# A change to a kernel

A Trainium2 kernel in Tile. Each change is traced through the code before it is run; then its result is given, and at the end why.

## The inputs

From the reference program:

~~~python
kernel_name = 'mk_adj_preln_d2_adj_512_76e627'
~~~

The reference program's inputs, by name, type and shape:

~~~text
x: float32 [4096, 512]
adj: float32 [4096, 4096]
L0_gnn_W: float32 [512, 512]
L1_gnn_weight: float32 [512, 512]
L1_gnn_bias: float32 [512]
L1_gnn_node_w: float32 [512, 1]
L1_gnn_edge_w: float32 [512, 512]
~~~

## The kernel

This version passes the check below. Parts that the changes do not touch are left out, as marked.

~~~python
# ... lines 1 to 5 stand in the diff
from concourse._compat import with_exitstack
from concourse.masks import make_identity
F32 = mybir.dt.float32
BF16 = mybir.dt.bfloat16
U32 = mybir.dt.uint32
I32 = mybir.dt.int32
AF = mybir.ActivationFunctionType
# ... lines 13 to 16 left out
P = 128
EPS = 1e-10
CLIP = 1.0 - 1e-7
LN_EPS = 1e-5
NEG_BIG = -9000000000000000.0
SEGMENTS = [0, 16, 8, 8, 7, 6, 6, 5] + [5] * 8 + [4] * 8 + [3] * 8
ROW_SLOTS = [0, 20, 14, 12, 11, 9, 9, 8, 8, 8, 6, 7, 6, 5, 5, 6, 5, 5, 5, 5, 5, 4, 5, 4] + [4] * 8
ROW_SUMS = 2
REST = 16
LIST_CAPS = (64, 24, 24, 24)
Z_MIN, Z_MAX = 1e-20, 1e30
# ... lines 28 to 33 stand in the diff
class RowMath:
    def __init__(self, nc, pool):
        self.nc, self.pool = nc, pool
    def tile(self, tag, T):
        W = T if T < 2 else -(-T // 8) * 8
        return self.pool.tile([P, W], F32, tag=f"{tag}{W}", name=tag)[:, :T]
# ... lines 40 to 85 left out
    def mul(self, a, b, T, tag="ml"):
# ... lines 87 to 89 left out
    def recip(self, a, T, tag="rc"):
# ... lines 91 to 106 left out
):
    nc = tc.nc
    N, D = x.shape
    NT = N // P
    DC = D // P
    T4 = 4
# ... lines 113 to 119 left out
    LAG = 2
    const = ctx.enter_context(tc.tile_pool(name="const", bufs=1))
# ... lines 122 to 127 left out
    def bank(tag, bufs):
        return psum.tile([P, CB], F32, tag=tag, name=tag, bufs=bufs)
# ... lines 130 to 169 left out
    with tc.tile_pool(name="ab", bufs=1) as ab:
        Y = [ab.tile([P, T2, D], F32, tag=f"Y{g}", name=f"Y{g}") for g in range(NT // T2)]
        G = [ab.tile([P, T2, 2], F32, tag=f"G{g}", name=f"G{g}") for g in range(NT // T2)]
        for g in range(NT // T2):
            xs = x_sb[g * T2 // T4][:, g * T2 % T4 : g * T2 % T4 + T2, :]
# ... lines 175 to 217 left out
        edge_sb = load_weight("w0", edge_w)
        weight_sb = load_weight("w1", weight)
        for g in range(NT // T2):
# ... lines 221 to 248 left out
            tm = ab.tile([P, T2, D], F32, tag="tm", name="tm", bufs=2)
# ... lines 250 to 278 left out
            xs = x_sb[g * T2 // T4][:, g * T2 % T4 : g * T2 % T4 + T2, :]
# ... lines 280 to 293 left out
            a = cd.tile([P, AB], F32, tag="adj", name="adj", bufs=6)
            nc.sync.dma_start(a, adj[r * P : (r + 1) * P, b * AB : (b + 1) * AB])
            adj_sb[r].append(a)
    with tc.tile_pool(name="c", bufs=1) as cp:
# ... lines 298 to 332 left out
        nc.scalar.activation(nexp, logit, AF.Exp, bias=ngm, accum_out=ls)
# ... lines 334 to 338 left out
    dp = ctx.enter_context(tc.tile_pool(name="d", bufs=1))
    bias_sb = dp.tile([P, D], F32, tag="bias", name="bias")
    nc.sync.dma_start(bias_sb, bias.partition_broadcast(P))
    e_sb, neg_max, zsum, acc, x1 = {}, {}, {}, {}, {}
# ... lines 343 to 349 left out
        ps = bank("mm", 4)
# ... lines 351 to 372 left out
    def attend(r, k):
        if k == 0:
            acc[r] = bank("sm", 2)
            x1[r] = dp.tile([P, D], F32, tag="x1", name="x1", bufs=2)
# ... lines 377 to 403 left out
    for r in range(NT):
# ... lines 405 to 407 left out
        for k in range(NCB + LAG):
            if r + 1 < NT and k < NCB:
                scores(r + 1, k)
            if k >= LAG:
                attend(r, k - LAG)
        finish(r)
@with_exitstack
def listed_path(
    ctx: ExitStack,
# ... lines 417 to 422 left out
    weight: bass.AP,
    bias: bass.AP,
# ... lines 425 to 427 left out
):
    nc = tc.nc
    N, D = x.shape
    NT = N // P
    DC = D // P
    T4 = 4
    T8 = 8
    NK = NT // T8
# ... lines 436 to 438 left out
    NS = ROW_SLOTS
    L1 = P // T8
    L2 = 2
    K2 = P // L2
    NW = N - P
    const = ctx.enter_context(tc.tile_pool(name="const", bufs=1))
    res = ctx.enter_context(tc.tile_pool(name="res", bufs=1))
    small = ctx.enter_context(tc.tile_pool(name="small", bufs=3))
    psum = ctx.enter_context(tc.tile_pool(name="psum", bufs=1, space=PSUM))
    dram = ctx.enter_context(tc.tile_pool(name="dram", bufs=1, space=DRAM))
    all_banks = [psum.tile([P, CB], F32, tag=f"bank{i}", name=f"bank{i}") for i in range(8)]
    dealt = {}
    def deal(**uses):
        for use, which in uses.items():
            dealt[use] = cycle([all_banks[i] for i in which])
    def bank(use):
        return next(dealt[use])
    deal(acc=(0, 1, 2), own=(3, 4), mm=(5,), end=(6, 7))
    rm = RowMath(nc, small)
    row_scalars, artanh_clipped, tanh, mul, recip = rm.tile, rm.artanh_clipped, rm.tanh, rm.mul, rm.recip
    W16 = 2 * T8
    def rsqrt(v, T, plus=0.0, low=None):
        w = row_scalars("rs_w", T)
        if low is None:
# ... lines 463 to 468 left out
        nc.vector.tensor_scalar(guess, half, -1.0, float(0x5F3759DF), ALU.mult, ALU.add)
        y = guess.bitcast(F32)
        for _ in range(3):
# ... lines 472 to 487 left out
    ends_of = {n: segment_ends(n, P, N) for n in sorted(set(SEGMENTS)) if n}
    starts = const.tile([P, 8 * sum(ends_of)], F32, tag="starts", name="starts")
    start_of, o = {}, 0
    for n, ends in ends_of.items():
        for i, c in enumerate([P] + ends[:-1]):
            nc.gpsimd.memset(starts[:, o + 8 * i : o + 8 * i + 8], float(P * (N - c)))
# ... lines 494 to 499 left out
    nc.vector.tensor_scalar(past, row_col, 1.0 / P, float(N), ALU.mult, ALU.add)
# ... lines 501 to 508 left out
    share = const.tile([P, K2], F32, tag="share", name="share")
# ... lines 510 to 517 left out
    over = const.tile([P, 4 * NT], F32, tag="over", name="over")
# ... lines 519 to 525 left out
    diag = const.tile([P, NT], F32, tag="diag", name="diag")
    nc.gpsimd.memset(diag[:, 0:1], 0.0)
    neg_e = const.tile([P, NT], F32, tag="neg_e", name="neg_e")
    y_end = const.tile([P, NT, 2], F32, tag="y_end", name="y_end")
# ... lines 530 to 534 left out
    g_off = [sum(NS[:t]) for t in range(NT + 1)]
# ... lines 536 to 541 left out
    vals_c = const.tile([P, NT], F32, tag="vals_c", name="vals_c")
# ... lines 543 to 552 left out
    ends = const.tile([P, NT, 2], F32, tag="ends", name="ends")
# ... lines 554 to 564 left out
    x1_dram = dram.tile([N, D], F32, tag="x1", name="x1")
# ... lines 566 to 569 left out
    def layernorm_relu(dst, xs):
        T = len(xs)
# ... lines 572 to 576 left out
        rstd, _ = rsqrt(mv[:, :T, 1], T, plus=LN_EPS)
# ... lines 578 to 605 left out
    class Ring:
        def __init__(self, rows):
            self.rows, self.next = rows, 0
        def take(self, n):
            if self.next + n > self.rows.shape[1]:
                self.next = 0
            self.next += n
            return self.rows[:, self.next - n : self.next, :]
    s_stack, a_stack = ExitStack(), ExitStack()
    s_pool = s_stack.enter_context(tc.tile_pool(name="s", bufs=1, side="right"))
    m_stack = ExitStack()
    mp = m_stack.enter_context(tc.tile_pool(name="m", bufs=1))
    m_sb = mp.tile([P, DC, D], F32, tag="m", name="m")
    rows_y = Ring(mp.tile([P, 12, YP], F32, tag="yg", name="yg"))
    a_pool = a_stack.enter_context(tc.tile_pool(name="a", bufs=1))
    ML = T8 * L2
    spread = s_pool.tile([ML, ML, K2], F32, tag="spread", name="spread")
    nc.scalar.copy(
        spread, ident[:ML, :ML].rearrange("p (m o) -> p m o", o=1).to_broadcast([ML, ML, K2])
    )
    CW = 8 * max(max(SEGMENTS[:T8]), T4 * max(SEGMENTS[T8:]))
# ... lines 627 to 629 left out
    rest_w = [REST] + [SEGMENTS[b * T8] * 8 for b in range(1, NK)]
    rest_dram = [dram.tile([T8 * P, w], F32, tag=f"rest{b}", name="rest") for b, w in enumerate(rest_w)]
    def scratch(tag, n, bufs=1, dt=F32):
        return s_pool.tile([P, CW], dt, tag=tag, name=tag, bufs=bufs)[:, :n]
    def count_positive(a):
        rows = a.shape[0]
        junk = s_pool.tile([P, CB], F32, tag="junk_l", name="junk", bufs=1)[:rows, : a.shape[1]]
        nc.vector.scalar_tensor_tensor(junk, a, 0.0, a, ALU.is_gt, ALU.bypass, accum_out=count_over()[:rows])
    def scan(t, cv, ci):
        ends = ends_of[SEGMENTS[t]]
        parts = parts_of_row[SEGMENTS[t]]
        s = 0
        for i, (c0, c1) in enumerate(zip(parts, parts[1:])):
            a = s_pool.tile([P, AW], F32, tag="adj", name="adj", bufs=3)[:, : c1 - c0]
            nc.sync.dma_start(a, adj[t * P : (t + 1) * P, c0:c1])
            junk = s_pool.tile([P, AW], BF16, tag="junk_s", name="junk", bufs=1)[:, : c1 - c0]
            nc.scalar.activation(
                junk, a, AF.Relu, scale=-1.0, accum_out=negative[:, 2 * t + i : 2 * t + i + 1]
            )
            c = c0
            while c < c1:
# ... lines 651 to 656 stand in the diff
        runs = []
        for t in tiles:
            if runs and NS[runs[-1][0]] == NS[t]:
                runs[-1][1] += 1
            else:
                runs.append([t, 1])
        return runs
    def slot_runs(tiles, W):
        for t0, T in alike(tiles):
            m = max(d for d in (1, 2, 4) if d * NS[t0] * W <= VW)
            for t in range(t0, t0 + T, m):
                yield t, min(m, t0 + T - t)
    def scan_unit(tiles):
        t0, T = tiles[0], len(tiles)
        n, K = SEGMENTS[t0], max(NS[t] for t in tiles)
        W = n * 8
# ... lines 673 to 680 stand in the diff
        nc.vector.scalar_tensor_tensor(
            by_tile(key), by_tile(ci), -float(P), start_of[n].to_broadcast([P, T, W]), ALU.mult, ALU.add
        )
        nc.vector.scalar_tensor_tensor(key, cv, 0.0, key, ALU.is_gt, ALU.mult)
        flat = lambda a: a.rearrange("p (s e) -> p s e", e=8)
        junk = flat(scratch("junk_u", T * W))
        last = flat(cv)[:, :, 7]
        nc.vector.scalar_tensor_tensor(junk[:, :, 0], last, 0.0, last, ALU.is_gt, ALU.bypass, accum_out=count_over())
        same = flat(scratch("same", T * W))[:, :, :7]
# ... lines 690 to 693 left out
        own = scratch("same", T * W)
        nc.vector.tensor_tensor(by_tile(own), by_tile(key), one_each(own_key[:, t0 : t0 + T], W), ALU.is_equal)
        junk = scratch("junk_u", T * W)
        nc.vector.tensor_mul(junk, own, cv)
# ... lines 698 to 704 stand in the diff
        for i in range(T):
            k = by_tile(key)[:, i, :]
            for r in range(R):
                best = top[:, (i * R + r) * 8 : (i * R + r + 1) * 8]
                nc.vector.max(out=best, in_=k)
                if r < R - 1:
                    left = scratch("left", W, 2)
# ... lines 712 to 714 left out
        if far:
            rest = by_tile(scratch("rest", T * W, 2))
        else:
            rest = top[:, :, K : K + REST]
            count_positive(top[:, 0, K + REST - 1 : K + REST])
        for t1, n in alike(tiles):
            K, ts = NS[t1], slice(t1 - t0, t1 - t0 + n)
            nc.vector.tensor_scalar(
                idx[:, g_off[t1] : g_off[t1 + n]].rearrange("p (t k) -> p t k", k=K),
                top[:, ts, :K],
# ... lines 725 to 729 left out
            if far:
                kth = top[:, ts, K - 1 : K].to_broadcast([P, n, W])
                nc.vector.tensor_tensor(rest[:, ts, :], by_tile(key)[:, ts, :], kth, ALU.is_lt)
        if far:
            nc.vector.tensor_mul(rest, rest, by_tile(key))
        o = t0 % T8 * P
# ... lines 736 to 742 stand in the diff
                pairs = s_pool.tile([P, VW], F32, tag="pairs", name="pairs", bufs=1)[:, : m * K * W]
                pairs = pairs.rearrange("p (t k w) -> p t k w", t=m, k=K)
                over_k = lambda a: by_tile(a)[:, i : i + m, :].rearrange("p t (o w) -> p t o w", o=1).to_broadcast(
                    [P, m, K, W]
                )
                over_w = top[:, i : i + m, :K].rearrange("p t (k o) -> p t k o", o=1).to_broadcast([P, m, K, W])
                nc.vector.tensor_tensor(pairs, over_k(key), over_w, ALU.is_equal)
                nc.vector.tensor_mul(pairs, pairs, over_k(cv))
# ... lines 751 to 757 stand in the diff
                junk = s_pool.tile([P, 8 * max(SEGMENTS)], F32, tag="junk_v", name="junk", bufs=1)[:, :W]
                nc.vector.scalar_tensor_tensor(
# ... lines 760 to 766 stand in the diff
                vals[:, g_off[t1] : g_off[t1 + n]].rearrange("p (t k) -> p t k", t=n),
# ... lines 768 to 790 stand in the diff
        k1 = s_pool.tile([P, CB], F32, tag="k1", name="k1", bufs=1)[:, : T8 * W]
        lo = 0 if b else L1
# ... lines 793 to 799 stand in the diff
        q = L1 // L2
        ps = bank("mm")
        for i in range(q):
# ... lines 803 to 808 stand in the diff
        for t in range(T8):
            nc.tensor.matmul(
                ps[:, t * K2 : (t + 1) * K2],
                spread[:, t * L2 : (t + 1) * L2, :].rearrange("p m k -> p (m k)"),
                lst2,
                start=True,
# ... lines 815 to 820 stand in the diff
            ps.rearrange("p (g k) -> p g k", k=K2),
            share.rearrange("p (o k) -> p o k", o=1).to_broadcast([P, T8, K2]),
        )
# ... lines 824 to 830 stand in the diff
        cu = part("cu", U32)
        nc.vector.tensor_scalar(cu, ku, 7, None, ALU.logical_shift_right)
        nc.vector.tensor_scalar(idx_c[:, ts], cu, -1.0, float(N), ALU.mult, ALU.add)
# ... lines 834 to 836 left out
        row = part("row", F32)
        nc.vector.tensor_add(row, row_f[:, ts], row_0[:, ts])
        nc.vector.scalar_tensor_tensor(idx_v[:, ts], idx_c[:, ts], float(N), row, ALU.mult, ALU.add)
# ... lines 840 to 863 stand in the diff
        return oh
    def diagonal(pool, weight):
        d = pool.tile([P, P], F32, tag="dg", name="dg", bufs=5)
        nc.scalar.activation(d, ident, AF.Copy, scale=weight)
        return d
    w0_sb = a_pool.tile([P, DC, D], F32, tag="w0", name="w0")
    nc.sync.dma_start(w0_sb, w0.rearrange("(c p) f -> p c f", p=P))
    def first_tile_block(pool, tiles):
        n = len(tiles)
        a0 = pool.tile([P, T4, P], F32, tag="a0", name="a0", bufs=2)[:, :n, :]
        nc.sync.dma_start(
            a0, adj_t[tiles[0] * P : (tiles[-1] + 1) * P, 0:P].rearrange("(t p) i -> p t i", p=P)
# ... lines 876 to 878 left out
    def midpoint_inputs(k):
        y, sums = ys[k], sums_of[k]
        both, rec = norm(sums, 2 * T8)
        xn, mn, mss = both[:, :T8], both[:, T8:], sums[:, T8:]
# ... lines 883 to 889 stand in the diff
        gam = mul(mul(mss, sl, T8), sl, T8, "Xss")
        nc.vector.tensor_scalar(gam, gam, -1.0, 1.0, ALU.mult, ALU.add)
        nc.vector.reciprocal(gam, gam)
        gm = row_scalars("gm", T8)
        nc.vector.tensor_scalar(gm, gam, 2.0, 1e-15, ALU.mult, ALU.max)
        nc.vector.tensor_scalar(y[:, :, D], gm, -1.0, None, ALU.add)
        nc.vector.tensor_scalar(y_end[:, k * T8 : (k + 1) * T8, 0], gm, -1.0, None, ALU.add)
        sg = mul(sl, gm, T8, "sg")
        for t in range(T8):
            nc.scalar.activation(y[:, t, :D], y[:, t, :D], AF.Copy, scale=sg[:, t : t + 1])
            if t % T4 == T4 - 1:
                q = k * T8 // T4 + t // T4
                nc.scalar.dma_start(quad_rows(y_dram, q), y[:, t + 1 - T4 : t + 1, :])
        if k == 0:
            nc.scalar.copy(y0, y[:, 0, :YD])
        a0 = [first_tile_block(a_pool, range(4 * q, 4 * q + 4)) for q in (2 * k, 2 * k + 1)]
        ps, pe = bank("acc"), bank("end")
        for cols, o in ((slice(0, D), ps), (slice(D, YD), pe[:, :2])):
            for t in range(T8):
# ... lines 909 to 925 stand in the diff
                nc.tensor.matmul(
# ... lines 927 to 947 stand in the diff
                ys[k] = a_pool.tile([P, T8, YP], F32, tag="y", name="y", bufs=2)
                nc.gpsimd.memset(ys[k][:, :, D + 1 :], 1.0)
                sums_of[k] = row_scalars("sums", 2 * T8)
            y, sums = ys[k], sums_of[k]
            hT = a_pool.tile([P, DC, T4 * P], F32, tag="hT", name="hT", bufs=1)
            transposed(hT, xs[q], T4)
            for t in range(T4):
                r = i * T4 + t
                junk = a_pool.tile([P, D], F32, tag="junk", name="junk", bufs=1)
                nc.scalar.activation(junk, xs[q][:, t, :], AF.Square, accum_out=sums[:, r : r + 1])
                ps = bank("acc")
                for c in range(DC):
                    nc.tensor.matmul(
                        ps, hT[:, c, t * P : (t + 1) * P], w0_sb[:, c, :], start=(c == 0), stop=(c == DC - 1)
                    )
# ... lines 963 to 985 stand in the diff
        )
    a_stack.close()
    b_stack = ExitStack()
    deal(acc=(0, 1), own=(2, 3, 4))
# ... lines 990 to 1002 stand in the diff
            for k in range(n):
# ... lines 1004 to 1020 stand in the diff
        pair = row_scalars("ends", 2 * T)
        den_in, alpha = pair[:, :T], pair[:, T:]
        o = 0
        for tiles, part in parts:
            n, r = part.shape[1], slice(tiles[0], tiles[-1] + 1)
            if tiles[0]:
                slots = slice(g_off[r.start], g_off[r.stop])
                nc.vector.tensor_mul(gam_of[:, slots], gam_of[:, slots], vals[:, slots])
                for t0, T0 in alike(range(r.start, r.stop)):
                    nc.vector.tensor_reduce(
                        den_in[:, o + t0 - r.start : o + t0 - r.start + T0],
                        gam_of[:, g_off[t0] : g_off[t0 + T0]].rearrange("p (t k) -> p t k", t=T0),
# ... lines 1033 to 1035 left out
                nc.vector.tensor_add(den_in[:, o : o + n], den_in[:, o : o + n], ends[:, r, 0])
                nc.vector.tensor_add(alpha[:, o : o + n], alpha_of[:, r], ends[:, r, 1])
            else:
                nc.vector.tensor_copy(den_in[:, o : o + n], ends[:, r, 0])
                nc.vector.tensor_copy(alpha[:, o : o + n], ends[:, r, 1])
            o += n
        raw = row_scalars("raw", T)
        for t in range(T):
            junk = bp.tile([P, D], F32, tag="junk_a", name="junk", bufs=1)
            nc.scalar.activation(junk, tm[t][:, :D], AF.Square, accum_out=raw[:, t : t + 1])
        sgn = row_scalars("sgn", T)
        nc.vector.tensor_scalar(sgn, den_in, 0.0, 2.0, ALU.is_ge, ALU.mult)
        den = row_scalars("den", T)
        nc.vector.tensor_scalar(den, den_in, -1.0, EPS, ALU.mult, ALU.max)
        nc.vector.tensor_max(den, den, den_in)
# ... lines 1051 to 1057 stand in the diff
        nc.vector.tensor_scalar(om, sq, -1.0, 1.0, ALU.mult, ALU.add)
        nc.vector.tensor_scalar(om, om, EPS, None, ALU.max)
        root, _ = norm(pair, 2 * T)
# ... lines 1061 to 1068 left out
        ls = mul(mul(mul(v, ra, T), recip(an, T), T), rd, T, "ls")
        us = row_scalars("us", T)
        for t in range(T):
# ... lines 1072 to 1081 stand in the diff
        nc.gpsimd.memset(r, 0.0)
    def attention_inputs(tiles, xs, scale):
        T, t0 = len(tiles), tiles[0]
        rows = slice(t0 * P, (t0 + T) * P)
        x1 = []
        for t in range(T):
            r = t0 + t
            xr = bp.tile([P, D], F32, tag="xr", name="xr", bufs=4)
            nc.scalar.dma_start(xr, tile_rows(x, r))
            nc.vector.scalar_tensor_tensor(xr, xs[:, t, :D], scale[:, t : t + 1], xr, ALU.mult, ALU.add)
            nc.sync.dma_start(tile_rows(x1_dram, r), xr)
            x1.append(xr)
# ... lines 1094 to 1100 stand in the diff
            r = t0 + t
            junk = bp.tile([P, D], F32, tag="junk_d", name="junk", bufs=1)
            nc.vector.scalar_tensor_tensor(
# ... lines 1104 to 1107 left out
        before = None
        for t in range(T):
            r = t0 + t
            ps = bank("own")
            for c in range(DC):
                nc.tensor.matmul(
                    ps, hT[:, c, t * P : (t + 1) * P], m_sb[:, c, :], start=(c == 0), stop=(c == DC - 1)
# ... lines 1115 to 1119 left out
            junk = bp.tile([P, D], F32, tag="junk_d", name="junk", bufs=1)
            nc.vector.scalar_tensor_tensor(
                junk, h[:, t, :D], 1.0, nw, ALU.mult, ALU.mult, accum_out=logit[:, r : r + 1]
            )
# ... lines 1124 to 1130 stand in the diff
        ps = bank("own")
        for c in range(DC):
            nc.tensor.matmul(
                ps[:, :n], gT0[:, c, :], hT[:, c, :n], start=(c == 0), stop=(c == DC - 1 and t0 == 0),
                skip_group_check=True,
            )
        p = bp.tile([P, CB], F32, tag="junk", name="p0", bufs=2)
        nc.scalar.activation(p[:, :n], ps[:, :n], AF.Exp, bias=neg_e[:, 0:1])
# ... lines 1139 to 1145 stand in the diff
        w = bp.tile([P, CB], F32, tag="junk", name="w0_", bufs=2)
        nc.vector.tensor_mul(w[:, :n], m[:, :n], a0)
        acc = bank("own")
        for t in range(T):
# ... lines 1150 to 1156 stand in the diff
        nT = bank("mm")
        nc.tensor.transpose(nT[:T, :P], neg_e[:, t0 : t0 + T], ident)
        by_row = bp.tile([P, CB], F32, tag="junk", name="by_row", bufs=2).rearrange("p (t i) -> p t i", i=P)
# ... lines 1160 to 1164 left out
            ps[:, :n], ones4[:T, :], by_row.rearrange("p t i -> p (t i)"), start=False, stop=True,
            skip_group_check=True,
# ... lines 1167 to 1173 stand in the diff
        nc.vector.tensor_mul(hub_rows, m[:, :n], hub_rows)
        zp = bank("own")
        for t in range(T):
# ... lines 1177 to 1236 stand in the diff
    nc.vector.tensor_scalar(tiny, vpos_c, TINY, None, ALU.is_ge)
    nc.vector.scalar_tensor_tensor(tiny, vpos_c, 0.0, tiny, ALU.is_gt, ALU.subtract, accum_out=count_over())
    nc.vector.tensor_scalar(vrec, vpos_c, TINY, None, ALU.max)
    nc.vector.reciprocal(vrec, vrec)
    nc.vector.scalar_tensor_tensor(z_hub, diag, 0.0, z_hub, ALU.is_gt, ALU.add)
    own_w = const.tile([P, NT], F32, tag="own_w", name="own_w")
    nc.vector.tensor_scalar(own_w, diag, 0.0, None, ALU.max)
    deal(acc=(0, 1, 5), mm=(2, 3, 4))
    dealt["own"] = dealt["mm"]
    b_stack.close()
    m_stack.close()
# ... lines 1248 to 1255 stand in the diff
    of = [{} for _ in range(NT)]
    up = [31, 27, 19, 15, 11, 7, 5, 3, 1]
    seq = up + [t for t in range(1, NT) if t not in up]
    seq.insert(NT - 3, 0)
    assert sorted(seq) == list(range(NT))
    AHEAD = 2
    taken, done = 0, 0
    def loads(n):
        nonlocal taken
        t, own = seq[n], of[n]
        own["x1"] = rows_own["x1"][n % 5]
        if t:
            for k, m, table in (("g_own", 3, g_dram), ("h_own", 4, h_dram)):
                own[k] = rows_own[k][n % m]
                nc.sync.dma_start(own[k], tile_rows(table, t)[:, :D])
        nc.sync.dma_start(own["x1"], tile_rows(x1_dram, t))
        if not t:
            return
        own["hg"] = []
        own["gg"] = rows_g[n % len(rows_g)]
        for k in range(NS[t] + 1):
            if k == min(NS[t], 3):
                gather(own["gg"], g_dram[:, :], idx_row[:, t : t + 1], last_row)
            while taken - done >= len(rows_h):
                yield
            own["hg"].append(rows_h[taken % len(rows_h)])
            taken += 1
            i = idx[:, g_off[t] + k : g_off[t] + k + 1] if k < NS[t] else idx_c[:, t : t + 1]
            gather(own["hg"][k], h_dram[:, :], i, last_row)
    class Loader:
        def __init__(self):
            self.n, self.it = 0, loads(0)
        def run(self, last):
            while self.n <= min(last, NT - 1):
                if next(self.it, True) is None:
                    return
                self.n += 1
                if self.n < NT:
                    self.it = loads(self.n)
            assert self.n > min(last, NT - 1)
    loader = Loader()
    def products(n):
        t, own = seq[n], of[n]
        K = NS[t]
        e = own["e"] = dp.tile([P, max(NS) + 1], F32, tag="e", name="e", bufs=3)[:, : K + 1]
        for k in range(K + 1):
            other = own["g_own"] if k < K else own["gg"][:, :D]
            junk = dp.tile([P, D], F32, tag="junk", name="junk", bufs=1)
            assert k < len(own["hg"])
# ... lines 1305 to 1308 left out
    def exponentials(n):
        t, own = seq[n], of[n]
        K, e = NS[t], own["e"]
# ... lines 1312 to 1316 left out
    def entries(n):
        t, own = seq[n], of[n]
        K, e, u = NS[t], own["e"], own["u"]
# ... lines 1320 to 1326 left out
        for k in range(ROW_SUMS):
            nc.vector.scalar_tensor_tensor(u, own["hg"][k], e[:, k : k + 1], u, ALU.mult, ALU.add)
    def sums(n):
        nonlocal done
        t, own = seq[n], of[n]
        K = NS[t]
        ps, pe = own["sums"] = bank("acc"), bank("end")
        nc.tensor.matmul(ps, hub[:, t * P : (t + 1) * P], h0[:, :D], start=True, stop=False)
        done += ROW_SUMS
        for k in range(ROW_SUMS, K):
            nc.tensor.matmul(ps, diagonal(dp, own["e"][:, k : k + 1]), own["hg"][k], start=False, stop=False)
            done += 1
            yield
        nc.tensor.matmul(ps, own["oh"], own["hg"][K], start=False, stop=True)
        nc.tensor.matmul(pe[:, 0:1], own["oh"], vrec[:, t : t + 1], start=True, stop=True)
        done += 1
    def first_sums(n):
        zcol = dp.tile([P, P], F32, tag="zc", name="zc", bufs=1)
        nc.vector.tensor_reduce(zcol, z0.rearrange("p (g i) -> p i g", i=P), AX.X, ALU.add)
        zps = bank("end")
        nc.tensor.matmul(zps[:, 0:1], zcol, ones, start=True, stop=True)
        of[n]["sums"] = None, zps
        of[n]["u"] = u0
    def joined(n):
        t, own = seq[n], of[n]
        ps, pe = own["sums"]
# ... lines 1353 to 1362 left out
    def transposed_sums(n):
        own = of[n]
        own["uT"] = dp.tile([P, DC, P], F32, tag="uT", name="uT", bufs=3)
        chunks_transposed(own["uT"], own["u"])
    def last_product(n):
        own = of[n]
        ps = own["ps"] = bank("mm")
        for c in range(DC):
            nc.tensor.matmul(ps, own["uT"][:, c, :], weight_sb[:, c, :], start=(c == 0), stop=(c == DC - 1))
        o = own["x1"]
        nc.vector.tensor_add(o, o, bias_sb)
    def rows_out(n):
        own = of[n]
        o = own["x1"]
# ... lines 1377 to 1383 stand in the diff
    lm = row_scalars("lm", 1)
    nc.vector.tensor_reduce(lm, logit, AX.X, ALU.max)
# ... lines 1386 to 1390 left out
    nexp = row_scalars("nexp", NT)
    nc.scalar.activation(nexp, logit, AF.Exp, bias=ngm, accum_out=ls)
# ... lines 1393 to 1399 stand in the diff
            nc.scalar.memzero(r)
    loader.run(AHEAD - 1)
    for n in range(-1, NT + 2):
# ... lines 1403 to 1409 left out
        if has(n) and seq[n]:
            todo.append(sums(n))
        if has(n + 1) and seq[n + 1]:
            todo.append(products(n + 1))
        step = 0
        while todo or step <= 3:
            if step == 3 and has(n - 2):
                rows_out(n - 2)
            for it in list(todo):
                if next(it, True):
                    todo.remove(it)
# ... lines 1421 to 1430 left out
    by_hand.close()
# ... lines 1432 to 1438 left out
    nc.vector.tensor_scalar(bad, gsum, float(NT), None, ALU.is_lt)
    ov = row_scalars("ov", 1)
    nc.vector.tensor_reduce(ov, over, AX.X, ALU.add)
# ... lines 1442 to 1444 left out
    ps = bank("mm")
# ... lines 1446 to 1457 left out
def kernel(x, adj, L0_gnn_W, L1_gnn_weight, L1_gnn_bias, L1_gnn_node_w, L1_gnn_edge_w):
# ... lines 1459 to 1461 left out
    adj = _np.asarray(adj)
# ... lines 1463 to 1474 left out
    for name, a in ins.items():
        a = _np.ascontiguousarray(a)
        arrays[f"in_{name}_dram"] = a
        args.append(nc.dram_tensor(f"in_{name}_dram", a.shape, mybir.dt.from_np(a.dtype), kind="ExternalInput").ap())
    shape, dtype = _OUT
    args.append(nc.dram_tensor("out_dram", shape, mybir.dt.from_np(_np.dtype(dtype)), kind="ExternalOutput").ap())
# ... lines 1481 to 1484 left out
~~~

## The check

Each version is built for the chip and then run in the instruction-level simulator with its race detector on. The run must end, and the outputs must be finite and agree with the reference within bounds. A version can fail by a data race, a semaphore race, a deadlock, NaN or inf, wrong values, a read of memory that it has not written, or a refusal by the build. The simulator fills memory that was never written with NaN and refuses most reads of bytes that still belong to an earlier tile. Tile gives a tile its slot at its first write; tiles of one tag take their slots in the order in which the code first writes them, while other ready work may be reordered; a deadlock over slots is found when the kernel is built. The race detector takes semaphore waits and drains, with what follows from them, as order. Queue order serves between TensorE's matmuls and transposes, except in the row-tile case below; on another engine it does not order a compute instruction's write after an earlier compute instruction's read, whatever the distance. It also counts as data races, when nothing orders them, two engines on one PSUM bank and 32-partition quadrant, reads included; two matmuls from different row tiles of one tiling mode into one bank and quadrant; and two Pool instructions in which different Q7 cores both read or both write the same 16 partitions, the cores being counted from each operand's start partition. A wait on an engine's compute instruction covers its earlier compute instructions. Most reads of SBUF or PSUM bytes last written under another tensor's name are refused, padding included.

## Change 1, to the kernel above

~~~diff
--- before.py
+++ after.py
@@ -1,5 +1,6 @@
-from itertools import chain, cycle
+from itertools import cycle
 from contextlib import ExitStack
+from typing import NamedTuple
 import concourse.bass as bass
 import concourse.tile as tile
 from concourse import bass_isa, mybir
@@ -28,6 +29,12 @@
 E_MAX = 80.0
 TINY = 1e-30
 ATANH_CLIP = 8.317766166719343
+class Did(NamedTuple):
+    vector: float
+    tensor: float = 0.0
+    wait: float = 0.0
+    pace: float = 0.0
+HELD = object()
 def segment_ends(n, first, last):
     a, b = first**0.5, last**0.5
     return [round((a + (b - a) * i / n) ** 2) for i in range(1, n)] + [last]
@@ -651,6 +658,7 @@
                 seg = a[:, c - c0 : ends[s] - c0]
                 nc.vector.max(out=cv[:, s, :], in_=seg)
                 nc.vector.max_index(ci[:, s, :], cv[:, s, :], seg)
+                yield Did(0.3 + 2.1e-3 * (ends[s] - c))
                 c = ends[s]
                 s += 1
     def alike(tiles):
@@ -673,8 +681,7 @@
         cv, ci = scratch("cv", T * W, 2), scratch("ci", T * W, 2, U32)
         for i, t in enumerate(tiles):
             o = slice(i * W, (i + 1) * W)
-            scan(t, *(a[:, o].rearrange("p (n e) -> p n e", e=8) for a in (cv, ci)))
-            yield
+            yield from scan(t, *(a[:, o].rearrange("p (n e) -> p n e", e=8) for a in (cv, ci)))
         key = scratch("key", T * W, 2)
         by_tile = lambda a: a.rearrange("p (t w) -> p t w", w=W)
         one_each = lambda a, w: a.rearrange("p (t o) -> p t o", o=1).to_broadcast([P, T, w])
@@ -698,7 +705,7 @@
         nc.vector.tensor_reduce(diag[:, t0 : t0 + T], by_tile(junk), AX.X, ALU.add)
         nc.vector.tensor_sub(cv, cv, junk)
         nc.vector.scalar_tensor_tensor(key, own, 0.0, key, ALU.is_equal, ALU.mult)
-        yield
+        yield Did(3.0)
         far = t0 >= T8
         R = -(-K // 8) if far else -(-(K + REST) // 8)
         top = s_pool.tile([P, 48], F32, tag="top", name="top", bufs=2)[:, : T * R * 8]
@@ -736,7 +743,7 @@
         nc.sync.dma_start(
             rest_dram[t0 // T8][o : o + T * P, :].rearrange("(t p) w -> p t w", p=P), rest
         )
-        yield
+        yield Did(2.0)
         if far:
             for t1, m in slot_runs(tiles, W):
                 i, j, K = t1 - t0, g_off[t1], NS[t1]
@@ -751,7 +758,7 @@
                 nc.vector.tensor_reduce(
                     vals[:, j : j + m * K].rearrange("p (t k) -> p t k", k=K), pairs, AX.X, ALU.add
                 )
-                yield
+                yield Did(0.3 + 3.2e-3 * m * K * W)
         else:
             for k in range(K):
                 j = g_off[t0] + k
@@ -760,7 +767,7 @@
                     junk, key, top[:, 0, k : k + 1], cv, ALU.is_equal, ALU.mult, accum_out=vals[:, j : j + 1]
                 )
                 if k % 4 == 3:
-                    yield
+                    yield Did(1.2)
         for t1, n in alike(tiles):
             nc.vector.tensor_reduce(
                 alpha_of[:, t1 : t1 + n],
@@ -768,23 +775,46 @@
                 AX.X,
                 ALU.add,
             )
-        yield
-    def weave(main, n, *others):
-        done = [0] * len(others)
-        for i, _ in enumerate(main):
-            for o, (it, m) in enumerate(others):
-                while done[o] * n < (i + 1) * m:
-                    done[o] += 1
-                    next(it, None)
-        for it, _ in others:
-            for _ in it:
-                pass
+        yield Did(0.5)
+    class Stream:
+        def __init__(self, pieces):
+            self.pieces, self.ready, self.held, self.over = pieces, 0.0, False, False
+    now = {"DVE": 0.0, "PE": 0.0}
+    def conduct(*streams):
+        while not streams[0].over:
+            at_hand = [s for s in streams if not s.held and not s.over]
+            s = next((s for s in at_hand if s.ready <= now["DVE"]), None)
+            if s is None:
+                now["DVE"] = min(s.ready for s in at_hand)
+                continue
+            did = next(s.pieces, None)
+            if did is None:
+                s.over = True
+            elif did is HELD:
+                s.held = True
+                continue
+            else:
+                now["DVE"] += did.vector
+                if did.tensor:
+                    now["PE"] = max(now["PE"], now["DVE"]) + did.tensor
+                if did.pace:
+                    s.ready = max(s.ready + did.pace, now["DVE"] - 10.0, now["PE"] - 10.0)
+                else:
+                    s.ready = now["DVE"] + did.wait
+                    if did.tensor:
+                        s.ready = max(s.ready, now["PE"])
+            for o in streams:
+                o.held = False
+    finished = set()
+    def until(*names):
+        while not finished.issuperset(names):
+            yield HELD
     def top_rounds(lst, key, n):
         for r in range(n // 8):
             top = lst[:, r * 8 : (r + 1) * 8]
             nc.vector.max(out=top, in_=key)
             nc.vector.match_replace(out=key, in_to_replace=top, in_values=key, imm_value=0.0)
-            yield
+            yield Did(0.9)
         count_positive(key)
     def rest_lists(b):
         W = rest_w[b]
@@ -793,7 +823,7 @@
         if lo:
             nc.vector.memset(k1, 0.0)
         nc.sync.dma_start(k1[lo:, :], rest_dram[b][lo * T8 :, :].rearrange("(l r) w -> l (r w)", r=T8))
-        yield
+        yield Did(0.0, wait=6.0)
         cap = LIST_CAPS[b]
         lst = s_pool.tile([P, max(LIST_CAPS)], F32, tag="lst", name="lst", bufs=1)[:, :cap]
         yield from top_rounds(lst, k1, cap)
@@ -803,6 +833,7 @@
             nc.tensor.matmul(ps[:ML, i * cap : (i + 1) * cap], ident[:, i:P:q], lst, start=True, stop=True)
         key = s_pool.tile([P, CB], F32, tag="key2", name="key2", bufs=1)[:ML, : q * cap]
         nc.scalar.copy(key, ps[:ML, : q * cap])
+        yield Did(0.5, wait=2.5)
         lst2 = s_pool.tile([ML, K2], F32, tag="lst2", name="lst2", bufs=1)
         yield from top_rounds(lst2, key, K2)
         ps = bank("mm")
@@ -815,6 +846,7 @@
                 stop=True,
                 skip_group_check=True,
             )
+        yield Did(0.5, wait=2.5)
         sh = s_pool.tile([P, CB], F32, tag="junk_l", name="sh", bufs=1).rearrange("p (g k) -> p g k", k=K2)
         nc.vector.tensor_mul(
             sh,
@@ -824,7 +856,7 @@
         part = lambda tag, dt: s_pool.tile([P, T8], dt, tag=tag, name=tag, bufs=1)
         kt = part("kt", F32)
         nc.vector.tensor_reduce(kt, sh, AX.X, ALU.add)
-        yield
+        yield Did(1.4)
         ts = slice(b * T8, b * T8 + T8)
         ku = part("ku", U32)
         nc.vector.tensor_copy(ku, kt)
@@ -840,24 +872,24 @@
         none = part("none", F32)
         nc.vector.tensor_scalar(none, kt, 0.0, float(N), ALU.is_equal, ALU.mult)
         nc.vector.tensor_add(idx_row[:, ts], row, none)
-        yield
         for t in range(max(b * T8, 1), b * T8 + T8):
             gather(vals_c[:, t : t + 1], adj_t_vals, idx_v[:, t : t + 1], last_entry)
-        yield
-    def lists_of(b):
-        if b:
-            units = [list(range(q * T4, q * T4 + T4)) for q in (2 * b + 1, 2 * b)]
-        else:
-            units = [[t] for t in range(T8 - 1, 0, -1)]
-        def pieces():
+        yield Did(1.5)
+    def scans():
+        for b in range(NK):
+            if b:
+                units = [list(range(q * T4, q * T4 + T4)) for q in (2 * b + 1, 2 * b)]
+            else:
+                units = [[t] for t in range(T8 - 1, 0, -1)]
             for u in units:
                 yield from scan_unit(u)
+            finished.add(f"slots{b}")
+    def rests():
+        for b in range(NK):
+            yield from until(f"slots{b}")
             yield from rest_lists(b)
-        n = 0
-        for u in units:
-            K, W = NS[u[0]], SEGMENTS[u[0]] * 8
-            n += len(u) + 3 + (len(list(slot_runs(u, W))) if b else K // 4)
-        return pieces(), n + LIST_CAPS[b] // 8 + K2 // 8 + 4
+            finished.add(f"lists{b}")
+        end_of_lists()
     def one_hot(pool, t, weight):
         oh = pool.tile([P, P], F32, tag="oh", name="oh", bufs=3)
         nc.vector.tensor_scalar(oh, rows_of, row_f[:, t : t + 1], weight, ALU.is_equal, ALU.mult)
@@ -883,7 +915,7 @@
         at = artanh_clipped(xn, T8)
         arg = mul(mul(mn, rec[:, :T8], T8), at, T8, "arg")
         th = tanh(arg, T8)
-        yield
+        yield Did(7.0, wait=3.0)
         s = mul(th, rec[:, T8:], T8, "s")
         sl = row_scalars("sl", T8)
         nc.vector.scalar_tensor_tensor(sl, mss, EPS * EPS, s, ALU.is_gt, ALU.mult)
@@ -909,17 +941,17 @@
                 nc.tensor.matmul(
                     o, a0[t // T4][:, t % T4, :], y[:, t, cols], start=(t == 0), stop=(t == T8 - 1)
                 )
-        yield
+        yield Did(1.5, wait=16.0)
         if k == 0:
             nc.scalar.copy(s0[:, :D], ps)
             nc.vector.tensor_copy(ends[:, 0, :], pe[:, :2])
         else:
             nc.vector.tensor_add(s0[:, :D], s0[:, :D], ps)
             nc.vector.tensor_add(ends[:, 0, :], ends[:, 0, :], pe[:, :2])
+            yield Did(0.9)
     def edge_product(edge_sb):
         edgeT = rows_y.rows.rearrange("p r d -> p (r d)")[:, : D * DC].rearrange("p (c f) -> p c f", c=DC)
         transposed(edgeT, edge_sb, DC)
-        yield
         for a in range(DC):
             ps = bank("own")
             for c in range(DC):
@@ -927,21 +959,20 @@
                     ps, edgeT[:, c, a * P : (a + 1) * P], edgeT[:, c, :], start=(c == 0), stop=(c == DC - 1)
                 )
             nc.scalar.copy(m_sb[:, a, :], ps)
-            yield
         nc.gpsimd.memset(rows_y.rows, 0.0)
     def hidden_rows():
         NQ = NT // T4
-        xs, chains = {}, []
+        xs = {}
         places = [hub[:, i * T4 * D : (i + 1) * T4 * D].rearrange("p (t d) -> p t d", d=D) for i in range(2)]
         places.append(a_pool.tile([P, T4, D], F32, tag="x", name="x"))
         def prepare(q):
             xs[q] = places[q % 3]
             nc.sync.dma_start(xs[q], quad_rows(x, q))
             layernorm_relu(xs[q], [xs[q][:, t, :] for t in range(T4)])
-        with tc.high_priority():
-            prepare(0)
+        prepare(0)
+        yield Did(6.0)
         prepare(1)
-        yield
+        yield Did(6.0, wait=2.0)
         for q in range(NQ):
             k, i = q // 2, q % 2
             if i == 0:
@@ -963,23 +994,29 @@
                 nc.scalar.copy(y[:, r, :D], ps)
                 junk = a_pool.tile([P, D], F32, tag="junk", name="junk", bufs=1)
                 nc.scalar.activation(junk, ps, AF.Square, accum_out=sums[:, T8 + r : T8 + r + 1])
+                yield Did(0.0, 4.6)
                 if t == 1 and q + 2 < NQ:
                     prepare(q + 2)
-                for c in chains:
-                    next(c, None)
-                yield
+                    yield Did(6.0, pace=0.01)
             if i:
-                chains = [midpoint_inputs(k)]
+                finished.add(f"rows{k}")
             if q == NQ - 2:
                 edge_sb = places[2]
                 nc.sync.dma_start(edge_sb, edge_w.rearrange("(c p) f -> p c f", p=P))
-        edge = edge_product(edge_sb)
-        with tc.high_priority():
-            for _ in chains[0]:
-                pass
-        for _ in edge:
-            yield
-    weave(hidden_rows(), NT + 4, lists_of(0))
+        edge_product(edge_sb)
+        yield Did(0.0)
+    def hidden_ends():
+        for k in range(NK):
+            yield from until(f"rows{k}")
+            yield Did(0.0, wait=5.0)
+            yield from midpoint_inputs(k)
+    by_hand = ExitStack()
+    by_hand.enter_context(tc.manual_schedule(engines={mybir.EngineType.DVE}))
+    s_scans, s_rests = Stream(scans()), Stream(rests())
+    s_ends = Stream(hidden_ends())
+    s_rows = Stream(hidden_rows())
+    conduct(s_rows, s_ends, s_rests, s_scans)
+    conduct(s_ends, s_rests, s_scans)
     for i in range(4):
         nc.sync.dma_start(
             hub[:, i * N // 4 : (i + 1) * N // 4], adj_t[0:P, i * N // 4 : (i + 1) * N // 4]
@@ -990,13 +1027,15 @@
     bp = b_stack.enter_context(tc.tile_pool(name="b", bufs=1))
     nw = bp.tile([P, D], F32, tag="nw", name="nw")
     nc.sync.dma_start(nw, node_w.rearrange("d one -> (d one)").partition_broadcast(P))
-    def midpoint_sums(t, dst):
+    LAG = 3
+    def midpoint_sums(t, dst, before):
         own = bp.tile([P, D], F32, tag="row", name="yown", bufs=2)
         nc.scalar.dma_start(own, tile_rows(y_dram, t)[:, :D])
         ps, pe = bank("acc"), bank("end")
         wh = hub[:, t * P : (t + 1) * P]
         nc.tensor.matmul(ps, wh, y0[:, :D], start=True, stop=False)
         nc.tensor.matmul(pe[:, :2], wh, y0[:, D:YD], start=True, stop=False)
+        oh = one_hot(bp, t, vals_c[:, t : t + 1])
         for k0 in range(0, NS[t], T4):
             n = min(T4, NS[t] - k0)
             yg, j0 = rows_y.take(n), g_off[t] + k0
@@ -1004,17 +1043,21 @@
                 j = j0 + k
                 gather(yg[:, k, :], y_dram[:, :], idx[:, j : j + 1], last_row)
                 nc.tensor.matmul(ps, diagonal(bp, vals[:, j : j + 1]), yg[:, k, :D], start=False, stop=False)
-                yield
+                yield Did(0.4 if j == g_off[t] else 0.0, 0.95, pace=1.3)
+                if k0 + k == LAG:
+                    yield from before()
             nc.scalar.copy(gam_of[:, j0 : j0 + n], yg[:, :, D])
         yg = rows_y.take(1)[:, 0, :]
         gather(yg, y_dram[:, :], idx_c[:, t : t + 1], last_row)
-        oh = one_hot(bp, t, vals_c[:, t : t + 1])
         nc.tensor.matmul(ps, oh, yg[:, :D], start=False, stop=True)
         nc.tensor.matmul(pe[:, :2], oh, yg[:, D:YD], start=False, stop=True)
-        d = diag[:, t : t + 1]
-        nc.vector.scalar_tensor_tensor(dst, own, d, ps, ALU.mult, ALU.add)
-        nc.vector.scalar_tensor_tensor(ends[:, t, :], y_end[:, t, :], d, pe[:, :2], ALU.mult, ALU.add)
-        yield
+        yield Did(0.0, 2.0, pace=1.3)
+        def rest():
+            d = diag[:, t : t + 1]
+            nc.vector.scalar_tensor_tensor(dst, own, d, ps, ALU.mult, ALU.add)
+            nc.vector.scalar_tensor_tensor(ends[:, t, :], y_end[:, t, :], d, pe[:, :2], ALU.mult, ALU.add)
+            yield Did(0.9, pace=0.01)
+        return rest
     def midpoint(parts):
         tm = [part[:, i, :] for _, part in parts for i in range(part.shape[1])]
         T = len(tm)
@@ -1051,7 +1094,7 @@
         den2 = row_scalars("den2", T)
         nc.vector.scalar_tensor_tensor(den2, sgn, -1.0, den, ALU.add, ALU.mult)
         rd = recip(den2, T, "rd")
-        yield
+        yield Did(3.5, wait=5.0)
         pair = row_scalars("pair", 2 * T)
         sq, om = pair[:, :T], pair[:, T:]
         nc.vector.tensor_mul(sq, mul(raw, rd, T), rd)
@@ -1072,10 +1115,10 @@
             nc.scalar.activation(tm[t][:, :D], tm[t][:, :D], AF.Relu, scale=ls[:, t : t + 1])
             junk = bp.tile([P, D], F32, tag="junk_a", name="junk", bufs=1)
             nc.scalar.activation(junk, tm[t][:, :D], AF.Square, accum_out=us[:, t : t + 1])
-        yield
+        yield Did(10.0, wait=1.4 * T)
         un, ru = norm(us, T)
         th = tanh(un, T)
-        yield
+        yield Did(2.0, wait=2.5)
         return mul(th, ru, T, "f")
     rows_gt = [bp.tile([P, YP], F32, tag=f"gt{i}", name="gt") for i in range(2)]
     for r in rows_gt:
@@ -1094,7 +1137,7 @@
         h = xs
         layernorm_relu(h, x1)
         nc.sync.dma_start(h_dram[rows, :].rearrange("(t p) d -> p t d", p=P), h[:, :, :D])
-        yield
+        yield Did(2.5 + 1.7 * T, wait=2.0)
         hT = bp.tile([P, DC, T4 * P], F32, tag="hT", name="hT", bufs=1)
         transposed(hT, h, T)
         def edge_rows(t, ps, gt):
@@ -1124,7 +1167,8 @@
             if before:
                 edge_rows(*before)
             before = (t, ps, gt)
-            yield
+            yield Did(1.7, 4.3)
+        yield Did(0.0, wait=1.5)
         edge_rows(*before)
         n = T * P
         a0 = first_tile_block(bp, tiles).rearrange("p t i -> p (t i)")
@@ -1139,7 +1183,7 @@
         tp = bank("own")
         for t in range(T):
             nc.tensor.transpose(tp[:, t * P : (t + 1) * P], p[:, t * P : (t + 1) * P], ident)
-        yield
+        yield Did(1.0, 2.5, wait=3.5)
         m = bp.tile([P, CB], F32, tag="junk", name="m0", bufs=2)
         nc.vector.scalar_tensor_tensor(m[:, :n], a0, 0.0, tp[:, :n], ALU.is_gt, ALU.mult)
         nc.vector.tensor_add(z0[:, :n], z0[:, :n], m[:, :n])
@@ -1150,7 +1194,7 @@
             nc.tensor.matmul(
                 acc, w[:, t * P : (t + 1) * P], h[:, t, :D], start=(t == 0), stop=(t == T - 1)
             )
-        yield
+        yield Did(2.0, 0.95 * T, wait=2.0)
         nc.vector.tensor_add(u0, u0, acc)
         if t0 == 0:
             return
@@ -1167,7 +1211,7 @@
         )
         p = bp.tile([P, CB], F32, tag="junk", name="ph", bufs=2)
         nc.scalar.activation(p[:, :n], ps[:, :n], AF.Exp)
-        yield
+        yield Did(1.3, 1.0, wait=2.0)
         m = bp.tile([P, CB], F32, tag="junk", name="mh", bufs=2)
         hub_rows = hub[:, rows]
         nc.vector.scalar_tensor_tensor(m[:, :n], hub_rows, 0.0, p[:, :n], ALU.is_gt, ALU.mult)
@@ -1177,60 +1221,60 @@
             nc.tensor.matmul(
                 zp[:, t : t + 1], m[:, t * P : (t + 1) * P], ones, start=True, stop=True, skip_group_check=True
             )
-        yield
+        yield Did(1.3, 0.6, wait=1.5)
         nc.vector.tensor_copy(z_hub[:, t0 : t0 + T], zp[:, :T])
     tm0 = s0[:, :D].rearrange("p (t d) -> p t d", t=1)
-    def first_tile():
-        f = yield from midpoint([([0], tm0)])
-        yield from attention_inputs([0], tm0, f)
     units = [list(range(k * T8, k * T8 + T8)) for k in range(NK - 1)]
     units += [list(range(24, 28)), [28, 29], [30, 31]]
     assert sorted(t for unit in units for t in unit) == list(range(NT))
     parts_of = {}
     def unit_sums(u):
-        parts_of[u] = []
+        parts_of[u] = [] if u else [([0], tm0)]
+        before = lambda: ()
         for i in range(0, len(units[u]), T4):
             tiles = [t for t in units[u][i : i + T4] if t]
             tm = bp.tile([P, T4, D], F32, tag="tm", name="tm", bufs=3)[:, : len(tiles), :]
             parts_of[u].append((tiles, tm))
             for i, t in enumerate(tiles):
-                yield from midpoint_sums(t, tm[:, i, :])
-    def unit_groups(u):
-        return sum(NS[t] + 1 for t in units[u])
+                before = yield from midpoint_sums(t, tm[:, i, :], before)
+        yield Did(0.0, wait=5.0)
+        yield from before()
     def unit_inputs(u):
-        yield
         f = yield from midpoint(parts_of[u])
         o = 0
         for tiles, tm in parts_of[u]:
             yield from attention_inputs(tiles, tm, f[:, o : o + len(tiles)])
             o += len(tiles)
-    def pieces_of(u):
-        return 5 + sum(len(tiles) + 5 for tiles, _ in parts_of[u])
-    weave(unit_sums(0), unit_groups(0), (first_tile(), 12), lists_of(1))
-    for u in (1, 2):
-        weave(unit_sums(u), unit_groups(u), (unit_inputs(u - 1), pieces_of(u - 1)), lists_of(u + 1))
-    s_stack.close()
-    hp = ctx.enter_context(tc.tile_pool(name="hp", bufs=1, side="right"))
-    rows_h = [hp.tile([P, D], F32, tag=f"hg{i}", name="hg") for i in range(16)]
-    for r in rows_h:
-        nc.scalar.memzero(r)
-    weight_sb = hp.tile([P, DC, D], F32, tag="weight", name="weight")
-    nc.sync.dma_start(weight_sb, weight.rearrange("(c p) f -> p c f", p=P))
-    bias_sb = hp.tile([P, D], F32, tag="bias", name="bias")
-    nc.sync.dma_start(bias_sb, bias.partition_broadcast(P))
-    rows_own = {k: [hp.tile([P, D], F32, tag=f"{k}{i}", name=k) for i in range(2)] for k in ("x1", "g_own", "h_own")}
-    c2 = unit_inputs(2)
-    def some_of(it, n):
-        for _ in range(n):
-            next(it, None)
-            yield
-    n = pieces_of(2)
-    weave(unit_sums(3), unit_groups(3), (some_of(c2, n * 2 // 3), n * 2 // 3))
-    weave(unit_sums(4), unit_groups(4), (c2, n - n * 2 // 3))
-    weave(unit_sums(5), unit_groups(5), (unit_inputs(3), pieces_of(3)))
-    for u in (4, 5):
-        for _ in unit_inputs(u):
-            pass
+    late = {}
+    def end_of_lists():
+        s_stack.close()
+        hp = ctx.enter_context(tc.tile_pool(name="hp", bufs=1, side="right"))
+        rows_h = [hp.tile([P, D], F32, tag=f"hg{i}", name="hg") for i in range(16)]
+        for r in rows_h:
+            nc.scalar.memzero(r)
+        weight_sb = hp.tile([P, DC, D], F32, tag="weight", name="weight")
+        nc.sync.dma_start(weight_sb, weight.rearrange("(c p) f -> p c f", p=P))
+        bias_sb = hp.tile([P, D], F32, tag="bias", name="bias")
+        nc.sync.dma_start(bias_sb, bias.partition_broadcast(P))
+        rows_own = {
+            k: [hp.tile([P, D], F32, tag=f"{k}{i}", name=k) for i in range(2)] for k in ("x1", "g_own", "h_own")
+        }
+        late.update(rows_h=rows_h, weight_sb=weight_sb, bias_sb=bias_sb, rows_own=rows_own)
+    def all_sums():
+        for u in range(len(units)):
+            yield from until(f"lists{min(u, NK - 1)}")
+            yield from unit_sums(u)
+            finished.add(f"sums{u}")
+    def all_inputs():
+        for u in range(len(units)):
+            yield from until(f"sums{u}")
+            yield from unit_inputs(u)
+    s_inputs = Stream(all_inputs())
+    s_sums = Stream(all_sums())
+    s_sums.ready = s_inputs.ready = now["DVE"]
+    conduct(s_inputs, s_sums, s_rests, s_scans)
+    by_hand.close()
+    rows_h, weight_sb, bias_sb, rows_own = (late[k] for k in ("rows_h", "weight_sb", "bias_sb", "rows_own"))
     nc.vector.tensor_scalar(vpos, vals, 0.0, None, ALU.max)
     nc.vector.tensor_scalar(vpos_c, vals_c, 0.0, None, ALU.max)
     tiny = bp.tile([P, NT], F32, tag="tiny", name="tiny")
@@ -1248,8 +1292,8 @@
     dp = ctx.enter_context(tc.tile_pool(name="d", bufs=1))
     for k, n in (("x1", 5), ("g_own", 3), ("h_own", 4)):
         rows_own[k] += [dp.tile([P, D], F32, tag=f"{k}{i}", name=k) for i in range(2, n)]
-    late = [dp.tile([P, D], F32, tag=f"hg{i}", name="hg") for i in range(30)]
-    rows_h += late
+    rows_d = [dp.tile([P, D], F32, tag=f"hg{i}", name="hg") for i in range(30)]
+    rows_h += rows_d
     rows_g = [dp.tile([P, YP], F32, tag=f"gg{i}", name="gg") for i in range(3)]
     h0 = s0
     z_all = dp.tile([P, NT], F32, tag="z_all", name="z_all")
@@ -1377,7 +1421,6 @@
         nc.vector.scalar_tensor_tensor(o, own["ps"], own["co"], o, ALU.mult, ALU.add)
         nc.sync.dma_start(tile_rows(out, seq[n]), o)
         own.clear()
-    by_hand = ExitStack()
     by_hand.enter_context(
         tc.manual_schedule(engines={mybir.EngineType.DVE, mybir.EngineType.PE, mybir.EngineType.Activation, mybir.EngineType.Pool})
     )
@@ -1393,7 +1436,7 @@
     gs = row_scalars("gs", 1)
     nc.gpsimd.partition_all_reduce(gs, ls, P, bass_isa.ReduceOp.add)
     nc.vector.tensor_scalar(natt, nexp, recip(gs, 1), None, ALU.mult)
-    for i, r in enumerate(rows_g + late):
+    for i, r in enumerate(rows_g + rows_d):
         if i % 2:
             nc.vector.memset(r, 0.0)
         else:
~~~

### Trace

1. Hunks in the diff's order.
 - Imports drop `chain` and add `NamedTuple`; `Did` and `HELD` are new.
 - `scan`, `scan_unit`, `top_rounds` and `rest_lists` yield `Did` records; some yields move or go.
 - `weave` becomes `Stream`/`conduct`/`until`, a clock model that picks which generator emits next.
 - `lists_of` splits into `scans` and `rests`.
 - `midpoint_inputs` yields with waits; `edge_product` is no longer a generator.
 - `hidden_rows` no longer drives `midpoint_inputs`; `hidden_ends` does.
 - `tc.manual_schedule` fixes DVE order for both phases.
 - `midpoint_sums` builds `oh` early and returns its two DVE reads of PSUM as `rest`.
 - `end_of_lists` opens the `hp` tiles; `late` becomes a dict and the old list `rows_d`.

2. Can `conduct` break in Python? `min(...)` over an empty `at_hand` would raise. In the first call `s_rows` never yields `HELD`. In the second, `rows0..rows3` are finished, so `s_ends` is free. In the third, `s_scans` or `s_rests` progresses until `lists3`, then `s_sums`, then `s_inputs`. Held flags clear on each progress and also when a stream ends, since of the branches on `did` only the `HELD` one has `continue`. This closes.

3. Are `rows_h` and the rest there when `late[k]` reads them? `end_of_lists()` runs in the same resume that adds `lists3`, and units 3 to 5 wait for `lists3`. `s_stack.close()` comes after the last emission of `scans` and `rests`. The names are bound.

4. `before` in `midpoint_sums`: does index `LAG = 3` always occur? Every `ROW_SLOTS` entry from 1 on is at least 4, so `k0 + k == LAG` is met once per tile. Tile t takes `acc` and `end` from two banks each; `rest(t)` is emitted after four products of t+1, and t+2 takes t's banks only later. `yown` has `bufs=2`, which matches. Closed for these banks.

5. Now the first phase's `acc`, dealt as `deal(acc=(0, 1, 2), ...)`. `midpoint_inputs` runs `ps, pe = bank("acc"), bank("end")`, emits its eight accumulating matmuls into each, then `yield Did(1.5, wait=16.0)`, and only after that reads `ps` with `nc.scalar.copy(s0[:, :D], ps)` or `nc.vector.tensor_add(s0[:, :D], s0[:, :D], ps)`. Every row of `hidden_rows` also does `ps = bank("acc")` and a matmul with `start=(c == 0)`. In the old code each row called `next(c, None)` once, so one row stood between write and read. How many now?

6. Run by the model for k = 2, where rows have no `prepare` (q = 6, 7, so `q + 2 < NQ` is false with NQ = 8). Let row 24 be emitted at 0; the same resume has added `rows2`. Its `Did(0.0, 4.6)` sets ready to about 4.6. `hidden_ends` yields `wait=5.0`, ready at 5.
 - 4.6: row 25, ready 9.2.
 - 5: first part of `midpoint_inputs`, DVE 7.0, now 12, ready 15.
 - 12: row 26, PE to 16.6.
 - about 15: second part takes bank X, now 16.5, ready 32.5.
 - about 16.6: row 27, bank X+1.
 - about 21.2: row 28, bank X+2.
 - about 25.8: row 29, bank X again.
 - 32.5: the read of X.

7. Scan pieces fill gaps and delay each row by at most one piece. With four or five segments over 128 to 4096 columns a piece costs at most about 0.3 + 2.1e-3 * 1515 = 3.5, commonly about 2, and the overshoot averages near 1.2. Three overshoots of that size sum to less than the slack of 6.7. So row 29 is emitted before the read on nearly any filling.

8. For k = 0 a `prepare` (6.0) intervenes. The second part ends near 19.5 and its read is ready near 35.5. Rows 11, 12 and 13 fall at about 22.6, 27.2 and 31.8 plus overshoots, and row 13 takes X. The slack is only 3.7, so this case is likely but not certain. k = 1 is the same; k = 3 has no rows left.

9. Does anything restore the old contents? `all_banks` are eight tiles made once, and `bank` is just `next(dealt[use])`, so no slot waits for a pending reader. Dependencies follow the traced order: midpoint matmuls into X, row 29's `start` matmul into X, row 29's ACT reads, then `tensor_add` from X. All of that is ordered, so no race is raised. The Trainium skill's PSUM page says a matmul with `first_mm` clears the bits over its bank and overwrites, so the midpoint sum is lost.

10. Effect: `s0[:, :D]` gains row 29's raw hidden product instead of the k = 2 contribution. `tm0` is `s0`, and it goes through `midpoint` and `attention_inputs` into tile 0's rows, the hub terms and `h0`. The numbers stay finite; `ends[:, 0, :]` comes from the `end` banks and keeps its own values.

11. Other places. With DVE order fixed, a slot of `tm` (`bufs=3`) could deadlock if `s_sums` emits the fourth tile's write before `unit_inputs` has used up the first. Unit 1's second half and unit 4 are the places. `until("lists…")` holds units back behind long scans, and `s_inputs` has priority, so the estimate favours release in time, though not by a wide margin. `oh` has three slots with one held at a time, and the T = 4 tags of `layernorm_relu` (width 8) differ from the width-16 `rec` held across the yield. The memory total of `hp` is unchanged.

12. Ranking: a slot deadlock would be met first, at the build, but it depends on the modelled pace and looks less likely. The overwritten `acc` bank is close to certain for k = 2 and likely for k = 0 and 1. The forecast is a clean run with wrong finite outputs.

Verdict before the run: it gives wrong values (chance of passing: 10 in 100).

### Result

The version deadlocked.

~~~text
DeadlockException: Deadlock detected!
Tile a0_4163 (needed by I-4164, InstDMACopy from kernel.py::906) is waiting for a slot of tag 'a0' (without tag= or offset=, a tile's tag is its name) of pool 'b' (bufs=2); all of that tag's slots are held by a0_3493, a0_3794.
Tile xr_3869 (needed by I-3870, InstDMACopy from kernel.py::1133) is waiting for a slot of tag 'xr' (without tag= or offset=, a tile's tag is its name) of pool 'b' (bufs=4); all of that tag's slots are held by xr_3607, xr_3611, xr_3615, xr_3865.
Tile yown_3547 (needed by I-3548, InstDMACopy from kernel.py::1033) is waiting for a slot of tag 'row' of pool 'b' (bufs=2); all of that tag's slots are held by yown_3442, yown_3502.
Tile tm_3441 (needed by I-3530, InstTensorScalarPtr from kernel.py::1057) is waiting for a slot of tag 'tm' (without tag= or offset=, a tile's tag is its name) of pool 'b' (bufs=3); all of that tag's slots are held by tm_2219, tm_2598, tm_2967.
Tile dg_3597 (needed by I-3598, InstActivation from kernel.py::899) is waiting for a slot of tag 'dg' (without tag= or offset=, a tile's tag is its name) of pool 'b' (bufs=5); all of that tag's slots are held by dg_3554, dg_3566, dg_3570, dg_3574, dg_3583.
Tile adj_3720 (needed by I-3721, InstDMACopy from kernel.py::651) is waiting for a slot of tag 'adj' (without tag= or offset=, a tile's tag is its name) of pool 's' (bufs=3); all of that tag's slots are held by adj_3541, adj_3600, adj_3684.
If the tiles on a line above must be live at the same time, raise bufs= for their tag or give some of them another tag.
  line 1524, in kernel: with tile.TileContext(nc) as tc:
~~~

## Trying a fix

Step 11 found it: tm_3441, unit 1's second half, is written by I-3530 before tm_2219's last readers in DVE's fixed order. The other tags stall behind. Steps 5 to 8's `acc` overwrite is mended too, and `rest_lists`' likewise exposed `mm` bank, which `nT` can take.

~~~diff
--- before.py
+++ after.py
@@ -847,5 +847,4 @@
                 skip_group_check=True,
             )
-        yield Did(0.5, wait=2.5)
         sh = s_pool.tile([P, CB], F32, tag="junk_l", name="sh", bufs=1).rearrange("p (g k) -> p g k", k=K2)
         nc.vector.tensor_mul(
@@ -936,4 +935,5 @@
             nc.scalar.copy(y0, y[:, 0, :YD])
         a0 = [first_tile_block(a_pool, range(4 * q, 4 * q + 4)) for q in (2 * k, 2 * k + 1)]
+        yield Did(1.5, wait=16.0)
         ps, pe = bank("acc"), bank("end")
         for cols, o in ((slice(0, D), ps), (slice(D, YD), pe[:, :2])):
@@ -942,5 +942,4 @@
                     o, a0[t // T4][:, t % T4, :], y[:, t, cols], start=(t == 0), stop=(t == T8 - 1)
                 )
-        yield Did(1.5, wait=16.0)
         if k == 0:
             nc.scalar.copy(s0[:, :D], ps)
@@ -1229,4 +1228,5 @@
     assert sorted(t for unit in units for t in unit) == list(range(NT))
     parts_of = {}
+    tm_of = []
     def unit_sums(u):
         parts_of[u] = [] if u else [([0], tm0)]
@@ -1234,4 +1234,7 @@
         for i in range(0, len(units[u]), T4):
             tiles = [t for t in units[u][i : i + T4] if t]
+            if len(tm_of) >= 3:
+                yield from until(tm_of[-3])
+            tm_of.append(f"tm{tiles[0]}")
             tm = bp.tile([P, T4, D], F32, tag="tm", name="tm", bufs=3)[:, : len(tiles), :]
             parts_of[u].append((tiles, tm))
@@ -1245,4 +1248,5 @@
         for tiles, tm in parts_of[u]:
             yield from attention_inputs(tiles, tm, f[:, o : o + len(tiles)])
+            finished.add(f"tm{tiles[0]}")
             o += len(tiles)
     late = {}
~~~

Each `tm` tile now waits in the emission for the third one before it to be used up. Its readers belong to an earlier unit whose sums are finished, so `conduct` always has a stream at hand. Both bank reads now follow their matmuls within one resume, and no space is added. The main risk is another slot or bank hazard in left-out lines, hidden so far by the build's refusal. Chance of passing: 66 in 100.

The patched version passed the check.

The pass confirms that the added order removes the refusal; on a chip the patched version was not run. It cures the fault. While gated, the sums cannot run ahead; at a gate before a unit's second part the last tile's `acc` and `end` banks also stay unread meanwhile. In `midpoint_inputs` the 16.0 wait no longer overlaps the matmuls. The two bank hunks were not tested alone. "Each `tm` tile now waits" is false for the first three, since the gate needs `len(tm_of) >= 3`.

## Why change 1 failed

The rule is in the check's text and the code: a tile takes its slot at its first write, and `tc.manual_schedule` keeps VectorE in the order of emission, so a reader emitted after that write cannot run first and release the slot. Before the change the same three slots stood here without a manual order, so ready work could be reordered around the waiting write.

On a chip. The build stops while the instructions are being ordered, so no program exists and nothing reaches a chip.

The trace in hindsight. Step 11 named the `tm` deadlock and set it aside with "the estimate favours release in time", though it printed no sum; step 12 repeated that. Its list of places was also too short: every part from the fourth on needs the slot of the part three before it.

The printed numbers give the estimate. Tiles 8 to 11 make 8+8+6+7+4 = 33 groups. Tile 12's write comes after 7 more groups and four of the next tile: 44 × 1.3 = about 57 after unit 1 starts. `midpoint` with T = 8 takes about 34 and tile 0's inputs about 22, so by then tiles 1 to 3 have barely begun. The `lists1` gate could delay the sums, but nothing ties it to the release. Stream priority orders emission only among ready streams.

The finding of steps 5 to 8 recounts correctly: by the model the third row after the midpoint matmuls retakes their `acc` bank. The build stopped first, so its wrong values were never run. In the patched version the 16.0 wait stands before `bank("acc")`, and matmuls and read are emitted together.

The trace missed a second hazard of this kind. The new `yield Did(0.5, wait=2.5)` after the `spread` matmuls leaves the only `mm` bank unread while `attention_inputs` may emit `nT = bank("mm")` and its transpose into it. The patched version drops that yield.

To carry over. When a change fixes an engine's order over interleaved generators, check for each tag that the old tile's last use on that engine, and every instruction there on which its last use on another engine depends, is emitted before the first instruction there that writes the new tile or waits for it. Demand an explicit gate, or at least add up both streams' printed times.
